# A change to a kernel

A Trainium2 kernel in raw Bass. Each change is traced through the code before it is run; then its result is given, and at the end why.

## The inputs

From the reference program:

~~~python
kernel_name = 'mk_seq_preln_d2_jaxref_r8_1d0784'
~~~

The reference program's inputs, by name, type and shape:

~~~text
L0_attn_x: float32 [2, 1024, 128]
L0_attn_Wq: float32 [128, 128]
L0_attn_Wk: float32 [128, 128]
L0_attn_Wv: float32 [128, 128]
L0_attn_Wo: float32 [128, 128]
L0_attn_W_gamma: float32 [16]
L0_attn_b_gamma: float32 [16]
L0_attn_W_lambda: float32 [16]
L0_attn_b_lambda: float32 [16]
L0_ffn_router_w: float32 [16, 128]
L0_ffn_bias: float32 [16]
L0_ffn_gate_w: float32 [16, 128, 128]
L0_ffn_up_w: float32 [16, 128, 128]
L0_ffn_down_w: float32 [16, 128, 128]
L0_ffn_sh_gate_w: float32 [128, 256]
L0_ffn_sh_up_w: float32 [128, 256]
L0_ffn_sh_down_w: float32 [256, 128]
L1_attn_A: float32 [128, 128]
L1_attn_B: float32 [128, 128]
L1_attn_C: float32 [128, 128]
L1_attn_gamma: float32 [128]
L1_attn_beta: float32 [128]
L1_ffn_q_w: float32 [128, 128]
L1_ffn_q_b: float32 [128]
L1_ffn_k_w: float32 [128, 64]
L1_ffn_k_b: float32 [64]
L1_ffn_v_w: float32 [128, 64]
L1_ffn_v_b: float32 [64]
L1_ffn_o_w: float32 [128, 128]
L1_ffn_o_b: float32 [128]
L1_ffn_router_w: float32 [128, 8]
L1_ffn_router_b: float32 [8]
L1_ffn_w1: float32 [8, 128, 256]
L1_ffn_b1: float32 [8, 256]
L1_ffn_w2: float32 [8, 256, 128]
L1_ffn_b2: float32 [8, 128]
~~~

## The kernel

This version passes the check below. Parts that the changes do not touch are left out, as marked.

~~~python
from contextlib import ExitStack
import concourse.bass as bass
from concourse import mybir
F32 = mybir.dt.float32
I32 = mybir.dt.int32
F16 = mybir.dt.float16
BF16 = mybir.dt.bfloat16
ALU = mybir.AluOpType
ACT = mybir.ActivationFunctionType
AX = mybir.AxisListType.X
B, T, D = 2, 1024, 128
P = 128
NT = B * T // P
TB = T // P
CH = 512
NC = B * T // CH
# ... lines 17 to 19 left out
H3, KPH = 16, 4
LAT = H3 * KPH
E1, TOPK = 8, 2
HG = 4
NHG = H3 // HG
# ... lines 25 to 28 left out
    def __init__(self, eng, sem, base=0):
        self.eng, self.sem, self.base, self.n = eng, sem, base, 0
# ... lines 31 to 40 left out
        link(nc.vector.scalar_tensor_tensor(out=t, in0=x, scalar=-0.5, in1=t, op0=ALU.mult, op1=ALU.mult))
        link(nc.vector.scalar_tensor_tensor(out=y, in0=t, scalar=1.5, in1=y, op0=ALU.add, op1=ALU.mult))
# ... lines 43 to 50 left out
    link(nc.vector.scalar_tensor_tensor(out=cv, in0=dif, scalar=0.25, in1=cv, op0=ALU.mult, op1=ALU.add))
    rsqrt(nc, link, rstd, cv, dif)
def layer_norm(nc, link, dst, src, stats, small, done, n=NT):
    for i in range(n):
        ins = nc.vector.bn_stats(stats[:, i, :], src[:, i, :])
# ... lines 56 to 60 left out
def build(nc, a, out, stage):
    ctx = ExitStack()
    with ctx:
        def sb(name, shape, dt=F32):
            return ctx.enter_context(nc.sbuf_tensor(name, shape, dt))
        def sem(name):
            return ctx.enter_context(nc.semaphore(name))
        banks = ctx.enter_context(nc.psum_tensor("banks", [P, 8, 512], F32))
        ps = [banks[:, i, :] for i in range(8)]
# ... lines 70 to 94 left out
def scoped(nc, own):
    def sb(name, shape, dt=F32):
        return own.enter_context(nc.sbuf_tensor(name, shape, dt))
    def sem(name):
        return own.enter_context(nc.semaphore(name))
    return sb, sem
def gated_recurrence(nc, own, a, m, g, ps):
    sb, sem = scoped(nc, own)
    x, xn, xT, stats, small, ident = (m[k] for k in ("x", "xn", "xT", "stats", "small", "ident"))
# ... lines 104 to 117 left out
    S = sb("S", [P, 2, T])
# ... lines 119 to 126 left out
    k_ps, w_done, S_done, qS_done, o_ps = (sem("a_" + n) for n in ("kps", "w", "S", "qS", "o"))
    def spread(gate):
        return gate.rearrange("p i (h o) -> p (i h) o", o=1).broadcast_to([P, NT * H1, DK])
    with nc.Block() as block:
        @block.sync
        def _(sp):
# ... lines 133 to 135 left out
            for k, name in enumerate(("W_gamma", "b_gamma", "W_lambda", "b_lambda")):
                src = a[name].rearrange("(o h) -> o h", o=1)
# ... lines 138 to 166 left out
        def _(pool):
            pool.wait_ge(ld_w, 48)
            for j in range(DK):
                src = wT[:, 1, j::DK].rearrange("p (h o) -> p h o", o=1).broadcast_to([P, H1, DK])
# ... lines 171 to 182 left out
        def _(pe):
# ... lines 184 to 200 left out
            for c in range(NC):
# ... lines 202 to 207 left out
                for k in range(2):
                    for i in range(4):
                        mm = nc.tensor.transpose(ps[2 * (c % 2) + k][:, P * i:P * i + P],
# ... lines 211 to 217 left out
            def key_column(n):
                if n >= 2:
                    pe.wait_ge(w_done, n - 1)
                for h in range(2):
                    c = T * (n // DK) + CH * h
                    mm = nc.tensor.matmul(ps[2 * (n % 2) + h][:], wk_rep[:, n % DK, :], xT[:, c:c + CH],
# ... lines 224 to 226 left out
            for n in range(B * DK):
# ... lines 228 to 231 left out
                for i in range(TB):
                    mm = nc.tensor.matmul(ps[4 + 2 * b + i // 4][:, P * (i % 4):P * (i % 4) + P],
# ... lines 234 to 237 left out
        def _(ve):
# ... lines 239 to 258 left out
            for k in range(2):
                link(nc.vector.tensor_tensor(gat[:, k], s1[:], bc(2 * k), ALU.mult))
                ins = nc.vector.tensor_tensor(gat[:, k], gat[:, k], bc(2 * k + 1), ALU.add)
# ... lines 262 to 278 left out
            for n in range(B * DK):
                b = n // DK
                ve.wait_ge(k_ps, n + 1)
                for h in range(2):
                    ins = nc.vector.tensor_tensor(w[:, n % 2, CH * h:CH * h + CH],
# ... lines 284 to 297 left out
def turn_tiles(nc, eng, ps, src, ident, ready, turned, first=0):
# ... lines 299 to 301 left out
def grouped_experts(nc, own, a, m, g, ps):
    sb, sem = scoped(nc, own)
    x, xn, xT, stats, small, ident = (m[k] for k in ("x", "xn", "xT", "stats", "small", "ident"))
    wt = sb("b_wt", [P, 2, 3, D])
    rw = sb("b_rw", [P, E0])
    bias = sb("b_bias", [P, E0])
# ... lines 308 to 318 left out
    ld_c, ld_w = sem("b_ld_c"), [sem("b_ld_w0"), sem("b_ld_w1")]
# ... lines 320 to 324 left out
    with nc.Block() as block:
        @block.sync
        def _(sp):
# ... lines 328 to 336 left out
            with nc.sync.Fori(1, W0 // 2) as f:
                for k in range(2):
                    sp.wait_ge(y_ps, f * (2 * NC) + (k - 1) * NC)
                    sp.dma_start(wt[:, k].rearrange("p m c -> p (m c)"),
                                 w[k, bass.ds(f, 1)].rearrange("o r c -> r (o c)")).then_inc(ld_w[k], 16)
        @block.scalar
        def _(act):
            for c in range(NC):
                act.wait_ge(xT_ps, 4 * c + 4)
                nc.scalar.copy(xT[:, CH * c:CH * c + CH], ps[c][:]).then_inc(xT_done, 1)
# ... lines 347 to 356 left out
        def _(pe):
            turn_tiles(nc, pe, ps, xn, ident, xn_done, xT_ps)
            pe.wait_ge(ld_c, 64)
            pe.wait_ge(xT_done, NC)
            for i in range(NT):
                mm = nc.tensor.matmul(ps[4][:, E0 * i:E0 * i + E0], xT[:, P * i:P * i + P], rw[:], start=True, stop=True)
            mm.then_inc(logit, 1)
# ... lines 364 to 370 left out
            def down(k, e, c):
                pe.wait_ge(hu_done, e * NC + (c + 3))
                pe.wait_ge(acc_done, e * NC + (c + 1))
                for i in range(4):
                    mm = nc.tensor.matmul(ps[4 + c % 2][:, P * i:P * i + P], act_[:, c, P * i:P * i + P],
                                          wt[:, k, 2, :], start=True, stop=True)
                mm.then_inc(y_ps, 1)
# ... lines 378 to 391 left out
        def _(ve):
# ... lines 393 to 428 left out
            def silu(e, c):
                ve.wait_ge(th_done, e * NC + (c + 1))
                nc.vector.scalar_tensor_tensor(out=act_[:, c, :], in0=th[:, c % 2, :], scalar=1.0, in1=ps[c % 2][:],
                                               op0=ALU.add, op1=ALU.mult).then_inc(gtmp, 1)
                ve.wait_ge(u_ps, e * NC + (c + 1))
                ve.wait_ge(gtmp, e * NC + (c + 1))
                nc.vector.tensor_tensor(act_[:, c, :], act_[:, c, :], ps[2 + c % 2][:], ALU.mult).then_inc(hu_done, 1)
            def accumulate(e, c):
                ve.wait_ge(y_ps, e * NC + (c + 1))
                for i in range(4 * c, 4 * c + 4):
                    ins = nc.vector.scalar_tensor_tensor(out=x[:, i, :], in0=ps[4 + c % 2][:, P * (i % 4):P * (i % 4) + P],
                                                         scalar=comb[:, i, bass.ds(e, 1)], in1=x[:, i, :],
                                                         op0=ALU.mult, op1=ALU.add)
                ins.then_inc(acc_done, 1)
# ... lines 443 to 462 left out
def gelu_recurrence(nc, own, a, m, g, ps):
    sb, sem = scoped(nc, own)
    x, xn, xT, stats, small, ident = (m[k] for k in ("x", "xn", "xT", "stats", "small", "ident"))
# ... lines 466 to 475 left out
    ld_w, dve, xn_done, xT_ps, xT_done = (sem("c_" + n) for n in ("ldw", "dve", "xn", "xT_ps", "xT"))
    zero, split, h1_done, hf_done, h2_done, z_ps, kept = (sem("c_" + n) for n in
                                                         ("zero", "split", "h1", "hf", "h2", "z", "kept"))
    y_ps, nrm, out_done = sem("c_y"), sem("c_nrm"), sem("c_out")
    xs = xT[:].rearrange("p (b t) -> p t b", b=B)
    with nc.Block() as block:
        @block.sync
        def _(sp):
            for k, name in enumerate(("AT", "BT", "CT")):
                sp.dma_start(wABC[:, k, :], a[name]).then_inc(ld_w, 16)
            for k, name in enumerate(("gamma", "beta")):
                sp.dma_start(gb[:, k, :], a[name].rearrange("(o e) -> o e", o=1).broadcast_to([P, D])).then_inc(ld_w, 16)
        @block.scalar
        def _(act):
            for c in range(NC):
                act.wait_ge(xT_ps, 4 * c + 4)
                nc.scalar.copy(xT[:, CH * c:CH * c + CH], ps[c][:]).then_inc(xT_done, 1)
            nc.scalar.preload_act_table(ACT.Gelu)
            with nc.scalar.Fori(0, T // RING) as r:
                for s in range(RING):
                    if s % HALF == 0:
                        act.wait_ge(kept, r * 2 + (s // HALF + 1))
                    z = ps[4 + 2 * (s // HALF) + s % 2][:, B * (s % HALF // 2):B * (s % HALF // 2) + B]
# ... lines 499 to 502 left out
        def _(pool):
            nc.gpsimd.memset(hall[:, 0, 0:2], 0.0).then_inc(kept, 2)
            with nc.gpsimd.Fori(0, T // RING) as r:
                for k in range(2):
                    pool.wait_ge(hf_done, r * RING + HALF * (k + 1))
                    nc.gpsimd.tensor_copy(hall[:, :, bass.ds(r * RING + k * HALF, HALF)],
                                          hf[:, HALF * k:HALF * k + HALF, :].rearrange("p t b -> p b t")).then_inc(kept, 1)
        @block.tensor
        def _(pe):
# ... lines 512 to 514 left out
            pe.wait_ge(split, 1)
            def inputs(k, par, t0):
                nc.tensor.matmul(ps[4 + 2 * k + par][:, 0:HALF], wABC[:, 1, :], xs[:, bass.ds(t0, HALF // 2, step=2), :],
                                 start=True, stop=True, skip_group_check=True)
            with nc.tensor.Fori(0, T // RING) as r:
                inputs(0, 0, r * RING)
                inputs(0, 1, r * RING + 1)
                for s in range(RING):
                    prev = (s - 1) % RING
                    z = ps[4 + 2 * (s // HALF) + s % 2][:, B * (s % HALF // 2):B * (s % HALF // 2) + B]
                    pe.wait_ge(h1_done, r * RING + (s + 1))
                    nc.tensor.matmul(z, A12[:, 1, :], h1[:, prev, :], start=False, stop=True, skip_group_check=True)
                    nc.tensor.matmul(z, A12[:, 0, :], h1[:, prev, :], start=False, stop=True, skip_group_check=True)
                    pe.wait_ge(h2_done, r * RING + (s + 1))
                    nc.tensor.matmul(z, A12[:, 0, :], h2[:, prev, :], start=False, stop=True,
                                     skip_group_check=True).then_inc(z_ps, 1)
                    if s in (4, 5):
                        inputs(1, s % 2, r * RING + (HALF + s % 2))
            for i in range(NT):
                if i == 0:
                    pe.wait_ge(kept, T // HALF + 2)
                hp = hall[:].rearrange("p b t -> p (b t)")[:, P * i:P * i + P]
                nc.tensor.matmul(ps[i // 4][:, P * (i % 4):P * (i % 4) + P], hp, wABC[:, 2, :],
                                 start=True, stop=True).then_inc(y_ps, 1)
        @block.vector
        def _(ve):
            link = Chain(ve, dve)
            nc.vector.memset(h1[:, RING - 1, :], 0.0).then_inc(h1_done, 1)
            nc.vector.memset(h2[:, RING - 1, :], 0.0).then_inc(h2_done, 1)
            nc.vector.memset(hf[:, RING - 1, :], 0.0).then_inc(zero, 2)
            layer_norm(nc, link, xn, x, stats, small, xn_done)
            ve.wait_ge(ld_w, 80)
            link(nc.vector.tensor_scalar(wABC[:, 0:2], wABC[:, 0:2], ZSCALE, None, ALU.mult))
            link(nc.vector.tensor_copy(A12[:, 0, :], wABC[:, 0, :]))
            link(nc.vector.tensor_copy(A1f[:], A12[:, 0, :]))
            nc.vector.tensor_tensor(A12[:, 1, :], wABC[:, 0, :], A1f[:], ALU.subtract).then_inc(split, 1)
            with nc.vector.Fori(0, T // RING) as r:
                for s in range(RING):
                    ve.wait_ge(hf_done, r * RING + (s + 1))
                    nc.vector.tensor_tensor(h2[:, s, :], hf[:, s, :], h1[:, s, :], ALU.subtract).then_inc(h2_done, 1)
            for i in range(NT):
                ve.wait_ge(y_ps, i + 1 if i % 4 else i + 4)
                ins = nc.vector.bn_stats(stats[:, i, :], ps[i // 4][:, P * (i % 4):P * (i % 4) + P])
            link(ins)
            ln_moments(nc, link, stats, small)
            for i in range(NT):
                ins = nc.vector.tensor_scalar(xn[:, i, :], ps[i // 4][:, P * (i % 4):P * (i % 4) + P],
                                              small[:, 0, i:i + 1], small[:, 1, i:i + 1], ALU.subtract, ALU.mult)
            link(ins)
            whole = lambda k: gb[:, k, :].rearrange("p (o e) -> p o e", o=1).broadcast_to([P, NT, D])
            link(nc.vector.tensor_tensor(xn[:], xn[:], whole(0), ALU.mult))
            link(nc.vector.tensor_tensor(xn[:], xn[:], whole(1), ALU.add))
            link(nc.vector.tensor_tensor(x[:], x[:], xn[:], ALU.add))
def attention_experts(nc, own, a, m, g, ps):
    sb, sem = scoped(nc, own)
    mla = sb("d_mla", [P, B * T])
    with ExitStack() as inner:
        attention(nc, inner, a, m, g, ps, mla)
    gelu_experts(nc, own, a, m, g, ps, mla)
PARTS = 3
# ... lines 575 to 582 stand in the diff
    for h in range(H3):
        for t, parts in enumerate(TERMS):
            for side in range(2):
                for k in range(KPH):
                    sel[side, h, k, h // HG, side, parts[side], h % HG, t * KPH + k] = 1
    return sel.reshape(P, NHG * 2 * PARTS * P)
def attention(nc, own, a, m, g, ps, mla):
    sb, sem = scoped(nc, own)
    x, xn, xT, stats, small, ident = (m[k] for k in ("x", "xn", "xT", "stats", "small", "ident"))
    banks = m["banks"]
    wqk = sb("d_wqk", [P, P])
    wv = sb("d_wv", [P, LAT])
    wo = sb("d_wo", [LAT, D])
    col = sb("d_col", [P, 3 + HG])
    vb = sb("d_vb", [P, LAT])
    sel = sb("d_sel", [P, NHG, 2, PARTS, P], BF16)
# ... lines 599 to 627 stand in the diff
            sp.dma_start(wqk[:], a["wqk"]).then_inc(ld_c, 16)
            sp.dma_start(wv[:], a["wv1"]).then_inc(ld_c, 16)
            sp.dma_start(wo[:], a["wo1"]).then_inc(ld_c, 16)
            sp.dma_start(col[:, 0:1], a["bqk"].rearrange("(p o) -> p o", o=1)).then_inc(ld_c, 16)
            sp.dma_start(col[:, 1:2], a["ob1"].rearrange("(p o) -> p o", o=1)).then_inc(ld_c, 16)
            sp.dma_start(col[:, 2:3 + HG], a["rows"]).then_inc(ld_c, 16)
            sp.dma_start(vb[:], a["vb1"].rearrange("(o e) -> o e", o=1).broadcast_to([P, LAT])).then_inc(ld_c, 16)
            sp.dma_start(sel[:].rearrange("p g s k c -> p (g s k c)"), a["sel"]).then_inc(ld_c, 16)
            sp.dma_start(idb[:], a["identb"]).then_inc(ld_c, 16)
        LOADS = 16 * 9
        @block.scalar
        def _(act):
            for c in range(NC):
                act.wait_ge(xT_ps, 4 * c + 4)
                nc.scalar.copy(xT[:, CH * c:CH * c + CH], ps[c][:]).then_inc(xT_done, 1)
            act.wait_ge(ld_c, LOADS)
            for c in range(NC):
# ... lines 645 to 682 stand in the diff
            for c in range(NC):
                act.wait_ge(mla_ps, c + 1)
                nc.scalar.activation(mla[:, CH * c:CH * c + CH], ps[4 + c][:], ACT.Identity, bias=col[:, 1:2]).then_inc(fin, 1)
        @block.gpsimd
        def _(pool):
            nc.gpsimd.memset(vs[:], 1.0).then_inc(vs_done, 1)
# ... lines 689 to 706 stand in the diff
            pe.wait_ge(ld_c, LOADS)
            for c in range(NC):
                pe.wait_ge(xT_done, c + 1)
                nc.tensor.matmul(ps[4 + c][:], wqk[:], xT[:, CH * c:CH * c + CH], start=True, stop=True).then_inc(qk_ps, 1)
# ... lines 711 to 813 stand in the diff
                pe.wait_ge(aoT_done, c + 1)
                nc.tensor.matmul(ps[4 + c][:], wo[:], aoT[:, CH * c:CH * c + CH], start=True, stop=True).then_inc(mla_ps, 1)
# ... lines 816 to 880 stand in the diff
    x, ident = m["x"], m["ident"]
    wt = sb("e_wt", [P, 2, 4, D])
    b1 = sb("e_b1", [P, 2 * E1])
    b1e = sb("e_b1e", [P, 2, 2])
    b2 = sb("e_b2", [E1, D])
    rw = sb("e_rw", [P, E1])
    rb = sb("e_rb", [P, E1])
    low = sb("e_low", [P, E1, E1])
    rank = sb("e_rank", [P, 2, NT, E1 * E1])
    rk = sb("e_rk", [P, NT, E1])
    pr = sb("e_pr", [P, NT, E1])
    tot = sb("e_tot", [P, NT])
    combT = sb("e_combT", [E1, B * T])
    act_ = sb("e_act", [P, 2, 2, CH])
    ld_c, ld_w = sem("e_ld_c"), [sem("e_ld_w0"), sem("e_ld_w1")]
    b_cur = sem("e_b_cur")
    dve, logit, arg, ex_done, comb_done = (sem("e_" + n) for n in ("dve", "logit", "arg", "ex", "comb"))
    cT_ps, cT_done, b_ps, h_ps, act_done, y_ps, acc_done = (sem("e_" + n) for n in
                                                           ("cT_ps", "cT", "b_ps", "h", "act", "y", "acc"))
    with nc.Block() as block:
        @block.sync
        def _(sp):
            w = a["moe1"].rearrange("(f k) r c -> k f r c", k=2)
            for k in range(2):
                sp.dma_start(wt[:, k].rearrange("p m c -> p (m c)"), w[k, 0]).then_inc(ld_w[k], 16)
            for dst, src in ((rw[:], a["router1"]), (b1[:], a["b1T"]), (b2[:], a["b2"]),
                             (rb[:], a["rb1"].rearrange("(o e) -> o e", o=1).broadcast_to([P, E1])),
                             (low[:].rearrange("p i j -> p (i j)"),
                              a["low_1"].rearrange("(o e) -> o e", o=1).broadcast_to([P, E1 * E1]))):
                sp.dma_start(dst, src).then_inc(ld_c, 16)
            with nc.sync.Fori(1, E1 // 2) as f:
                for k in range(2):
                    sp.wait_ge(y_ps, f * (2 * NC) + ((k - 1) * NC + 2))
                    sp.dma_start(wt[:, k].rearrange("p m c -> p (m c)"),
                                 w[k, bass.ds(f, 1)].rearrange("o r c -> r (o c)")).then_inc(ld_w[k], 16)
        @block.scalar
        def _(act):
# ... lines 918 to 920 left out
            for c in range(NC):
                act.wait_ge(cT_ps, 4 * c + 4)
                nc.scalar.copy(combT[:, CH * c:CH * c + CH], ps[4 + c % 2][0:E1, :]).then_inc(cT_done, 1)
            nc.scalar.preload_act_table(ACT.Gelu)
            with nc.scalar.Fori(0, E1 // 2) as f:
              for k in range(2):
                e = f * 2 + k
                nc.scalar.copy(b1e[:, k], b1[:, bass.ds(e * 2, 2)]).then_inc(b_cur, 1)
                act.wait_ge(b_cur, e + 1)
                for c in range(NC):
                    act.wait_ge(y_ps, e * NC + (c + 1))
                    for h in range(2):
                        act.wait_ge(h_ps, e * (2 * NC) + (2 * c + h + 1))
                        nc.scalar.activation(act_[:, c % 2, h, :], ps[2 * (c % 2) + h][:], ACT.Gelu,
                                             bias=b1e[:, k, h:h + 1]).then_inc(act_done, 1)
        @block.tensor
        def _(pe):
            pe.wait_ge(ld_c, 80)
            for i in range(NT):
                mm = nc.tensor.matmul(ps[6][:, E1 * i:E1 * i + E1], mla[:, P * i:P * i + P], rw[:], start=True, stop=True)
            mm.then_inc(logit, 1)
# ... lines 942 to 948 left out
            for i in range(NT):
                c = i // 4
                mm = nc.tensor.matmul(ps[c][:, P * (i % 4):P * (i % 4) + P], combT[:, P * i:P * i + P], b2[:],
                                      start=True, stop=True)
            mm.then_inc(b_ps, 1)
            pe.wait_ge(acc_done, 2)
            def up(k, e, c):
                if k or c >= 2:
                    pe.wait_ge(act_done, e * (2 * NC) + 2 * (c - 1))
                for h in range(2):
                    nc.tensor.matmul(ps[2 * (c % 2) + h][:], wt[:, k, h, :], mla[:, CH * c:CH * c + CH],
                                     start=True, stop=True).then_inc(h_ps, 1)
            def down(k, e, c):
                pe.wait_ge(act_done, e * (2 * NC) + (2 * c + 2))
                pe.wait_ge(acc_done, e * NC + (c + 1))
                for i in range(4):
                    for h in range(2):
                        mm = nc.tensor.matmul(ps[4 + c % 2][:, P * i:P * i + P], act_[:, c % 2, h, P * i:P * i + P],
                                              wt[:, k, 2 + h, :], start=(h == 0), stop=(h == 1))
                mm.then_inc(y_ps, 1)
            with nc.tensor.Fori(0, E1 // 2) as f:
# ... lines 970 to 981 left out
        def _(ve):
# ... lines 983 to 986 left out
            ve.wait_ge(ld_c, 80)
# ... lines 988 to 991 left out
            nc.vector.tensor_tensor(pr[:], pr[:], wide(tot[:], E1), ALU.subtract).then_inc(arg, 1)
# ... lines 993 to 1003 left out
            nc.vector.tensor_tensor(pr[:], pr[:], wide(tot[:], E1), ALU.mult).then_inc(comb_done, 1)
            ve.wait_ge(b_ps, 1)
            for c in range(NC):
                xs = x[:, 4 * c:4 * c + 4, :].rearrange("p i d -> p (i d)")
                ins = nc.vector.tensor_tensor(xs, xs, ps[c][:], ALU.add)
            ins.then_inc(acc_done, 2)
            ve.wait_ge(acc_done, 2)
            with nc.vector.Fori(0, E1) as e:
                for c in range(NC):
                    ve.wait_ge(y_ps, e * NC + (c + 3))
                    for i in range(4 * c, 4 * c + 4):
                        ins = nc.vector.scalar_tensor_tensor(out=x[:, i, :], in0=ps[4 + c % 2][:, P * (i % 4):P * (i % 4) + P],
                                                             scalar=pr[:, i, bass.ds(e, 1)], in1=x[:, i, :],
                                                             op0=ALU.mult, op1=ALU.add)
                    ins.then_inc(acc_done, 1)
_STAGE = 4
def kernel(**inputs):
# ... lines 1021 to 1025 left out
    arrays = {
# ... lines 1027 to 1037 left out
        "rows": np.stack([np.tile(np.isin(np.arange(32), MAX_ROW + np.arange(PARTS)), HG)]
# ... lines 1039 to 1058 left out
~~~

## The check

Each version is built for the chip and then run in the instruction-level simulator with its race detector on. The run must end, and the outputs must be finite and agree with the reference within bounds. A version can fail by a data race, a semaphore race, a deadlock, NaN or inf, wrong values, a read of memory that it has not written, or a refusal by the build. The simulator fills memory that was never written with NaN and refuses most reads of bytes that still belong to an earlier tile. The race detector takes semaphore waits and drains, with what follows from them, as order. Queue order serves between TensorE's matmuls and transposes, except in the row-tile case below; on another engine it does not order a compute instruction's write after an earlier compute instruction's read, whatever the distance. It also counts as data races, when nothing orders them, two engines on one PSUM bank and 32-partition quadrant, reads included; two matmuls from different row tiles of one tiling mode into one bank and quadrant; and two Pool instructions in which different Q7 cores both read or both write the same 16 partitions, the cores being counted from each operand's start partition. A wait on an engine's compute instruction covers its earlier compute instructions. Most reads of SBUF or PSUM bytes last written under another tensor's name are refused, padding included.

## Change 1, to the kernel above

~~~diff
--- before.py
+++ after.py
@@ -575,8 +575,13 @@
 TERMS = ((0, 0), (0, 1), (1, 0), (1, 1), (0, 2), (2, 0))
 MAX_ROW = len(TERMS) * KPH
 GROUPS = B * NHG
-K_AT, Q_AT = 1, 3
 UNITS = HG * TB
+AHEAD = 4
+PIECES = 4
+PIECE = T // PIECES
+TURN_AT = 6
+MAX_AT = UNITS - 2
+READ = 2 * PIECES
 def selections():
     import numpy as np
     sel = np.zeros((2, H3, KPH, NHG, 2, PARTS, HG, 32), np.float32)
@@ -599,29 +604,40 @@
     idb = sb("d_idb", [P, P], BF16)
     qk = sb("d_qk", [P, B * T])
     part = sb("d_part", [P, PARTS, B * T], BF16)
-    vall = sb("d_vall", [P, NT, H3, KPH])
+    vall = sb("d_vall", [P, GROUPS, TB, HG, KPH])
     vs = sb("d_vs", [P, 2, TB, HG, 32])
-    kall = sb("d_kall", [P, T], BF16)
+    rows = sb("d_rows", [P, 2, GROUPS, T], BF16)
     km = sb("d_km", [P, 2, HG, T], BF16)
-    qs = sb("d_qs", [P, T], BF16)
-    qm = sb("d_qm", [P, T], BF16)
+    qh = sb("d_qh", [P, 2, HG, T], BF16)
+    qm = sb("d_qm", [P, 2, T], BF16)
     mx = sb("d_mx", [P, 2, TB, HG])
-    mtop = sb("d_mtop", [P, 2, TB, HG])
+    mtop = sb("d_mtop", [P, TB, HG])
     mrow = sb("d_mrow", [P, TB, HG, 32], BF16)
     NE = 2 * HG
     ex = sb("d_ex", [P, NE, T])
     ot = sb("d_ot", [P, T])
     rs = sb("d_rs", [P, TB, HG])
     ao = sb("d_ao", [P, NT, LAT])
-    aoT = sb("d_aoT", [LAT, B * T])
+    aoT = xT[0:LAT]
     ld_c, dve, xn_done, xT_ps, xT_done = (sem("d_" + n) for n in ("ldc", "dve", "xn", "xT_ps", "xT"))
     qk_ps, qk_done, split, v_ps, v_done, hs_in = (sem("d_" + n) for n in ("qk_ps", "qk", "split", "v_ps", "v", "hs"))
-    k_ps, k_out, q_ps, q_out, km_done, vs_done = (sem("d_" + n) for n in ("k_ps", "k_out", "q_ps", "q_out", "km", "vs"))
+    r_ps, r_out, km_done, qh_done, vs_done = (sem("d_" + n) for n in ("r_ps", "r_out", "km", "qh", "vs"))
     s_ps, s_max, m_done, qm_ps, qm_out = (sem("d_" + n) for n in ("s_ps", "smax", "m", "qm_ps", "qm_out"))
     e_ps, e_done, pv, ot_done, ot_ps, ao_done = (sem("d_" + n) for n in ("e_ps", "e", "pv", "ot", "ot_ps", "ao"))
     aoT_ps, aoT_done, mla_ps, fin = (sem("d_" + n) for n in ("aoT_ps", "aoT", "mla_ps", "fin"))
     ready, mdve, rs_done = sem("d_ready"), sem("d_mdve"), sem("d_rs")
     aov = ao[:].rearrange("p (b s) (g c) -> p b g s c", b=B, g=NHG)
+    SPREADS = [(n, side, h) for n in range(GROUPS) for side in (1, 0) for h in range(2)]
+    def bank_of(i):
+        return ps[2 + i % 6]
+    def groups(engine, body):
+        body(0, 0, False, 2)
+        body(1, 1, True, 2)
+        with engine.Fori(1, GROUPS // 2 - 1) as f:
+            for k in range(2):
+                body(f * 2 + k, k, True, 2)
+        body(GROUPS - 2, 0, True, 1)
+        body(GROUPS - 1, 1, True, 0)
     with nc.Block() as block:
         @block.sync
         def _(sp):
@@ -645,38 +661,37 @@
                 act.wait_ge(qk_ps, c + 1)
                 nc.scalar.activation(qk[:, CH * c:CH * c + CH], ps[4 + c][:], ACT.Identity, bias=col[:, 0:1]).then_inc(qk_done, 1)
             nc.scalar.preload_act_table(ACT.Exp)
-            def k_rows(n):
+            for i, (n, side, h) in enumerate(SPREADS):
+                act.wait_ge(r_ps, i + 1)
+                dst = rows[:, side, n, CH * h:CH * h + CH]
+                if side:
+                    nc.scalar.activation(dst, bank_of(i)[:], ACT.Identity, bias=col[:, 2:3]).then_inc(r_out, 1)
+                else:
+                    nc.scalar.copy(dst, bank_of(i)[:]).then_inc(r_out, 1)
+            def q_rows(n, k):
                 for h in range(2):
-                    act.wait_ge(k_ps, n * 2 + (h + 1))
-                    nc.scalar.activation(kall[:, CH * h:CH * h + CH], ps[h][:], ACT.Identity,
-                                         bias=col[:, 2:3]).then_inc(k_out, 1)
-            def q_rows(n, dst, made, taken):
-                for h in range(2):
-                    act.wait_ge(made, n * 2 + (h + 1))
-                    nc.scalar.copy(dst[:, CH * h:CH * h + CH], ps[h][:]).then_inc(taken, 1)
-            def group(n, more):
+                    act.wait_ge(qm_ps, n * 2 + (h + 1))
+                    nc.scalar.copy(qm[:, k, CH * h:CH * h + CH], ps[h][:]).then_inc(qm_out, 1)
+            def take_outputs(n, h):
+                act.wait_ge(pv, n * (TB * PIECES) + (READ + (TB - 1) * PIECES + 2 * (h + 1)))
+                nc.scalar.copy(ot[:, CH * h:CH * h + CH], ps[6 + h][:]).then_inc(ot_done, 1)
+            def group(n, k, before, after):
                 for u in range(UNITS):
                     act.wait_ge(e_ps, n * UNITS + (u + 1))
                     if u % HG == 0:
-                        act.wait_ge(pv, n * TB + (u // HG + 1))
-                    nc.scalar.activation(ex[:, (u % NE), :], banks[:, 2 + 2 * (u % 2):4 + 2 * (u % 2), :].rearrange("p k c -> p (k c)"),
+                        act.wait_ge(pv, n * (TB * PIECES) + ((u // HG - 2) * PIECES + PIECES + READ))
+                    nc.scalar.activation(ex[:, u % NE, :], banks[:, 2 + 2 * (u % 2):4 + 2 * (u % 2), :].rearrange("p k c -> p (k c)"),
                                          ACT.Exp, scale=0.5).then_inc(e_done, 1)
-                    if more and u == K_AT + 1:
-                        k_rows(n + 1)
-                    if more and u == Q_AT + 1:
-                        q_rows(n + 1, qs, q_ps, q_out)
-                act.wait_ge(pv, n * TB + (TB + 2))
-                nc.scalar.copy(ot[:], banks[:, 6:8, :].rearrange("p k c -> p (k c)")).then_inc(ot_done, 1)
-                if more:
-                    q_rows(n + 1, qm, qm_ps, qm_out)
-            k_rows(0)
-            q_rows(0, qs, q_ps, q_out)
-            q_rows(0, qm, qm_ps, qm_out)
-            with nc.scalar.Fori(0, GROUPS // 2 - 1) as f:
-                for k in range(2):
-                    group(f * 2 + k, True)
-            group(GROUPS - 2, True)
-            group(GROUPS - 1, False)
+                    if before and u in (2, 3):
+                        if u == 2:
+                            act.wait_ge(ot_ps, n)
+                        take_outputs(n - 1, u - 2)
+                    if after and u == MAX_AT:
+                        q_rows(n + 1, 1 - k)
+            q_rows(0, 0)
+            groups(nc.scalar, group)
+            for h in range(2):
+                take_outputs(GROUPS - 1, h)
             for c in range(NC):
                 act.wait_ge(aoT_ps, 4 * c + 4)
                 nc.scalar.copy(aoT[:, CH * c:CH * c + CH], ps[c][0:LAT, :]).then_inc(aoT_done, 1)
@@ -689,18 +704,34 @@
             nc.gpsimd.memset(mrow[:].rearrange("p s h c -> p (s h c)"), 0.0).then_inc(ready, 1)
             pool.wait_ge(xn_done, NT)
             nc.gpsimd.tensor_tensor(x[:], x[:], xn[:], ALU.add).then_inc(hs_in, 1)
-            pool.wait_ge(v_done, NT // 4)
+            def one_head_rows(dst, side, n, done):
+                for hh in range(HG):
+                    src = rows[:, side, bass.ds(n, 1), :].rearrange("p o t -> p (o t)")
+                    nc.gpsimd.tensor_tensor(dst[:, hh, :], src, col[:, 3 + hh:4 + hh].broadcast_to([P, T]), ALU.mult).then_inc(done, 1)
+            def values_of(n, k):
+                src = vall[:, bass.ds(n, 1)].rearrange("p o s h k -> p (o s) h k")
+                nc.gpsimd.tensor_copy(vs[:, k, :, :, 0:KPH], src).then_inc(vs_done, 1)
+            pool.wait_ge(ld_c, LOADS)
+            pool.wait_ge(r_out, 4)
+            one_head_rows(km[:, 0], 1, 0, km_done)
+            pool.wait_ge(r_out, 8)
+            one_head_rows(qh[:, 1], 0, 1, qh_done)
+            pool.wait_ge(v_done, B)
             pool.wait_ge(vs_done, 1)
-            vv = vall[:].rearrange("p (b s) (g h) k -> p b g s (h k)", b=B, g=NHG)
-            with nc.gpsimd.Fori(0, B) as b:
-                with nc.gpsimd.Fori(0, NHG // 2) as hp:
-                    for k in range(2):
-                        n = b * NHG + hp * 2 + k
-                        pool.wait_ge(ot_done, n + 1)
-                        for h in range(HG):
-                            src = vv[:, bass.ds(b, 1), bass.ds(hp * 2 + k, 1), :, KPH * h:KPH * h + KPH]
-                            ins = nc.gpsimd.tensor_copy(vs[:, k, :, h, 0:KPH], src.rearrange("p a c s k -> p (a c s) k"))
-                        ins.then_inc(vs_done, 1)
+            values_of(0, 0)
+            def group(n, k, more):
+                if more:
+                    pool.wait_ge(s_ps, n * (2 * UNITS) + 2 * UNITS)
+                    one_head_rows(qh[:, k], 0, n + 2, qh_done)
+                pool.wait_ge(e_ps, n * UNITS + 1)
+                one_head_rows(km[:, 1 - k], 1, n + 1, km_done)
+                pool.wait_ge(pv, n * (TB * PIECES) + (READ + 1))
+                values_of(n + 1, 1 - k)
+            pool.wait_ge(r_out, len(SPREADS))
+            with nc.gpsimd.Fori(0, GROUPS // 2 - 1) as f:
+                for k in range(2):
+                    group(f * 2 + k, k, True)
+            group(GROUPS - 2, 0, False)
         @block.tensor
         def _(pe):
             turn_tiles(nc, pe, ps, xn, ident, xn_done, xT_ps)
@@ -711,103 +742,115 @@
             for i in range(NT):
                 nc.tensor.matmul(ps[i // 8][:, LAT * (i % 8):LAT * (i % 8) + LAT], xT[:, P * i:P * i + P], wv[:],
                                  start=True, stop=True).then_inc(v_ps, 1)
-            pe.wait_ge(v_done, NT // 4)
-            pe.wait_ge(split, 1)
-            pe.wait_ge(ready, 1)
-            def select(bank, hg, side, b, h, stop):
+            pe.wait_ge(qk_done, NC)
+            def spread(i):
+                n, side, h = SPREADS[i]
+                c = (n // NHG) * T + CH * h
+                if i >= 6:
+                    pe.wait_ge(r_out, i - 5)
                 for k in range(PARTS):
-                    mm = nc.tensor.matmul(bank[:], sel[:, bass.ds(hg, 1), side, k, :].rearrange("p o c -> p (o c)"),
-                                          part[:, k, bass.ds(b * T + CH * h, CH)],
-                                          start=(k == 0), stop=(k == PARTS - 1 and stop), skip_group_check=True)
-                return mm
-            def k_select(n):
-                if not isinstance(n, int) or n:
-                    pe.wait_ge(ao_done, n)
+                    if i < 4:
+                        pe.wait_ge(split, PARTS * (c // CH) + k + 1)
+                    mm = nc.tensor.matmul(bank_of(i)[:], sel[:, n % NHG, side, k, :], part[:, k, c:c + CH],
+                                          start=(k == 0), stop=(k == PARTS - 1))
+                mm.then_inc(r_ps, 1)
+            def scores(n, k, u):
                 for h in range(2):
-                    select(ps[h], n % NHG, 1, n // NHG, h, True).then_inc(k_ps, 1)
-            def q_select(n):
-                pe.wait_ge(k_out, n * 2 + 2)
+                    if not isinstance(n, int) or n or u:
+                        pe.wait_ge(s_max, n * (2 * UNITS) + (2 * u + h - 1))
+                    nc.tensor.matmul(ps[h][:], qh[:, k, u % HG, P * (u // HG):P * (u // HG) + P],
+                                     rows[:, 1, bass.ds(n, 1), CH * h:CH * h + CH].rearrange("p o t -> p (o t)"),
+                                     start=True, stop=True).then_inc(s_ps, 1)
+            def scores_after(n, k, u, after):
+                if u + AHEAD < UNITS:
+                    if after >= 1:
+                        scores(n + 1, 1 - k, u + AHEAD)
+                elif after >= 2:
+                    if u + AHEAD == UNITS:
+                        pe.wait_ge(qh_done, n * HG + 3 * HG)
+                    scores(n + 2, k, u + AHEAD - UNITS)
+            def q_and_max(n, seen):
+                pe.wait_ge(m_done, n + 1)
+                pe.wait_ge(s_max, seen)
                 for h in range(2):
-                    select(ps[h], n % NHG, 0, n // NHG, h, True).then_inc(q_ps, 1)
-            def scores(n, k, u):
-                st, hh = u // HG, u % HG
-                if u == 0:
-                    pe.wait_ge(q_out, n * 2 + 2)
-                if st == 0:
-                    pe.wait_ge(km_done, n * HG + (hh + 1))
-                for h in range(2):
-                    if 2 * u + h >= 2:
-                        pe.wait_ge(s_max, n * (2 * UNITS) + (2 * u + h - 1))
-                    nc.tensor.matmul(ps[h][:], qs[:, P * st:P * st + P], km[:, k, hh, CH * h:CH * h + CH],
-                                     start=True, stop=True).then_inc(s_ps, 1)
-            def q_and_max(n):
-                pe.wait_ge(m_done, n + 1)
-                for h in range(2):
-                    select(ps[h], n % NHG, 0, n // NHG, h, False)
+                    nc.tensor.matmul(ps[h][:], idb[:], rows[:, 0, bass.ds(n, 1), CH * h:CH * h + CH].rearrange("p o t -> p (o t)"),
+                                     start=True, stop=False, skip_group_check=True)
                     for i in range(4):
                         st = 4 * h + i
                         mm = nc.tensor.matmul(ps[h][:, P * i:P * i + P], mrow[:, st].rearrange("p h c -> p (h c)"), idb[:],
                                               start=False, stop=True, skip_group_check=True)
                     mm.then_inc(qm_ps, 1)
-                pe.wait_ge(qm_out, n * 2 + 2)
-            def exps(n, k, u):
+            def weights(n, k, u):
                 tt, hh = u // HG, u % HG
-                if u >= 2:
+                if not isinstance(n, int) or n or u >= 2:
                     pe.wait_ge(e_done, n * UNITS + (u - 1))
                 for h in range(2):
                     mm = nc.tensor.matmul(ps[2 + 2 * (u % 2) + h][:], km[:, k, hh, P * tt:P * tt + P],
-                                          qm[:, CH * h:CH * h + CH], start=True, stop=True)
+                                          qm[:, k, CH * h:CH * h + CH], start=True, stop=True)
                 mm.then_inc(e_ps, 1)
-            def values(n, k, tt):
-                pe.wait_ge(e_done, n * UNITS + HG * (tt + 1))
-                for h in range(2):
-                    for hh in range(HG):
-                        mm = nc.tensor.matmul(ps[6 + h][32 * hh:32 * hh + 32, :], vs[:, k, tt, hh, :],
-                                              ex[:, (HG * tt + hh) % NE, CH * h:CH * h + CH],
-                                              start=(tt == 0), stop=(tt == TB - 1),
-                                              tile_position=(0, 32 * hh), skip_group_check=True)
+            def values(n, k, v):
+                tt, piece = v // PIECES, v % PIECES
+                if piece == 0:
+                    pe.wait_ge(e_done, n * UNITS + HG * (tt + 1))
+                c = PIECE * piece
+                for hh in range(HG):
+                    mm = nc.tensor.matmul(ps[6 + c // CH][32 * hh:32 * hh + 32, c % CH:c % CH + PIECE], vs[:, k, tt, hh, :],
+                                          ex[:, (HG * tt + hh) % NE, c:c + PIECE],
+                                          start=(tt == 0), stop=(tt == TB - 1),
+                                          tile_position=(0, 32 * hh), skip_group_check=True)
                 mm.then_inc(pv, 1)
-            LAG = 2
-            def group(n, k, more):
-                pe.wait_ge(vs_done, n + 2)
-                if more:
-                    done = 0
-                for u in range(UNITS + LAG):
-                    if u < UNITS:
-                        exps(n, k, u)
-                    if u % HG == LAG - 1 and u > HG:
-                        if u // HG == 1:
-                            pe.wait_ge(ot_done, n + 2)
-                        values(n, k, u // HG - 1)
-                    if more:
-                        if u == K_AT:
-                            k_select(n + 1)
-                        if u == Q_AT:
-                            q_select(n + 1)
-                        if Q_AT < u:
-                            upto = min(UNITS, (u - Q_AT) * UNITS // (UNITS + LAG - 1 - Q_AT))
-                            while done < upto:
-                                scores(n + 1, 1 - k, done)
-                                done += 1
-                if more:
-                    q_and_max(n + 1)
-                else:
-                    pe.wait_ge(ao_done, n + 1)
-                pe.wait_ge(ot_done, n + 3)
+            def turn_outputs(n, seen):
+                pe.wait_ge(ot_done, n * 2 + 2)
+                pe.wait_ge(s_max, seen)
                 for i in range(TB):
                     mm = nc.tensor.transpose(ps[i // 4][:, P * (i % 4):P * (i % 4) + P], ot[:, P * i:P * i + P], ident[:])
                 mm.then_inc(ot_ps, 1)
-            k_select(0)
-            q_select(0)
+            def group(n, k, before, after):
+                seen = lambda u: n * (2 * UNITS) + (2 * UNITS + 2 * (u + AHEAD))
+                for u in range(UNITS):
+                    if u == 0:
+                        pe.wait_ge(qm_out, n * 2 + 2)
+                        pe.wait_ge(km_done, n * HG + HG)
+                    weights(n, k, u)
+                    if before and u < PIECES:
+                        values(n - 1, 1 - k, UNITS - PIECES + u)
+                    if u == PIECES:
+                        pe.wait_ge(vs_done, n + 2)
+                    if u >= PIECES:
+                        if before and u in (PIECES, PIECES + 2):
+                            pe.wait_ge(ot_done, n * 2 - 1 + (u - PIECES) // 2)
+                        values(n, k, u - PIECES)
+                    if before and u == TURN_AT:
+                        turn_outputs(n - 1, seen(u) if after else GROUPS * 2 * UNITS)
+                    if before and u == TURN_AT and after:
+                        pe.wait_ge(ao_done, n)
+                    if u == MAX_AT + 1 and after:
+                        pe.wait_ge(qm_out, n * 2 + 4)
+                    scores_after(n, k, u, after)
+                    if u == MAX_AT and after:
+                        q_and_max(n + 1, seen(u + 1) if after == 2 else GROUPS * 2 * UNITS)
+            for i in range(4):
+                spread(i)
+            pe.wait_ge(qh_done, HG)
+            pe.wait_ge(v_done, B)
+            done = 4
             for u in range(UNITS):
                 scores(0, 0, u)
-            q_and_max(0)
-            with nc.tensor.Fori(0, GROUPS // 2 - 1) as f:
-                for k in range(2):
-                    group(f * 2 + k, k, True)
-            group(GROUPS - 2, 0, True)
-            group(GROUPS - 1, 1, False)
-            pe.wait_ge(ao_done, B * NHG + 1)
+                while done < len(SPREADS) and done < 4 + (u + 1):
+                    spread(done)
+                    done += 1
+            pe.wait_ge(qh_done, 2 * HG)
+            pe.wait_ge(ready, 1)
+            for u in range(AHEAD):
+                scores(1, 1, u)
+            q_and_max(0, 2 * (UNITS + AHEAD))
+            pe.wait_ge(r_out, len(SPREADS))
+            groups(nc.tensor, group)
+            for v in range(UNITS - PIECES, UNITS):
+                values(GROUPS - 1, 1, v)
+            pe.wait_ge(ao_done, GROUPS - 1)
+            turn_outputs(GROUPS - 1, GROUPS * 2 * UNITS)
+            pe.wait_ge(ao_done, GROUPS)
             for i in range(NT):
                 nc.tensor.transpose(ps[i // 4][0:LAT, P * (i % 4):P * (i % 4) + P], ao[:, i, :], ident[:]).then_inc(aoT_ps, 1)
             for c in range(NC):
@@ -816,65 +859,74 @@
         @block.vector
         def _(ve):
             link = Chain(ve, dve)
-            nc.vector.memset(rs[:], 0.0).then_inc(pv, 2)
-            nc.vector.memset(ot[:, 0:2], 0.0).then_inc(ot_done, 2)
-            nc.vector.memset(ao[:, 0, 0:2], 0.0).then_inc(ao_done, 1)
+            nc.vector.memset(rs[:], 0.0).then_inc(pv, READ)
             layer_norm(nc, link, xn, x, stats, small, xn_done)
-            ve.wait_ge(qk_done, NC)
-            for k in range(PARTS):
-                link(nc.vector.tensor_copy(part[:, k, :], qk[:]))
-                if k < PARTS - 1:
-                    link(nc.vector.tensor_tensor(qk[:], qk[:], part[:, k, :], ALU.subtract))
-            nc.vector.memset(mx[:], 0.0).then_inc(split, 1)
-            ve.wait_ge(ld_c, LOADS)
-            for c in range(NT // 4):
-                ve.wait_ge(v_ps, NT)
-                nc.vector.tensor_tensor(vall[:, 4 * c:4 * c + 4].rearrange("p i h k -> p i (h k)"),
-                                        ps[c // 2][:, LAT * 4 * (c % 2):LAT * 4 * (c % 2) + LAT * 4].rearrange("p (i e) -> p i e", i=4),
-                                        vb[:].rearrange("p (o e) -> p o e", o=1).broadcast_to([P, 4, LAT]),
-                                        ALU.add).then_inc(v_done, 1)
+            for c in range(NC):
+                ve.wait_ge(qk_done, c + 1)
+                at = slice(CH * c, CH * c + CH)
+                for k in range(PARTS):
+                    nc.vector.tensor_copy(part[:, k, at], qk[:, at]).then_inc(split, 1)
+                    if k < PARTS - 1:
+                        ve.wait_ge(split, PARTS * c + k + 1)
+                        link(nc.vector.tensor_tensor(qk[:, at], qk[:, at], part[:, k, at], ALU.subtract))
+                if c == 0:
+                    for b in range(B):
+                        ve.wait_ge(v_ps, NT)
+                        nc.vector.tensor_tensor(vall[:, NHG * b:NHG * b + NHG].rearrange("p g s h k -> p s g (h k)"),
+                                                ps[b][:].rearrange("p (s g e) -> p s g e", s=TB, g=NHG),
+                                                vb[:].rearrange("p (o g e) -> p o g e", o=1, g=NHG).broadcast_to([P, TB, NHG, HG * KPH]),
+                                                ALU.add).then_inc(v_done, 1)
+                if c == 1:
+                    ve.wait_ge(ld_c, LOADS)
+                    ve.wait_ge(r_out, 4)
+                    for hh in range(HG):
+                        nc.vector.tensor_scalar(qh[:, 0, hh, :], rows[:, 0, 0, :], col[:, 3 + hh:4 + hh], None,
+                                                ALU.mult).then_inc(qh_done, 1)
             NM = 6
-            def maxima(n, k):
-                ve.wait_ge(k_out, n * 2 + 2)
-                for hh in range(HG):
-                    nc.vector.tensor_scalar(km[:, k, hh, :], kall[:], col[:, 3 + hh:4 + hh], None, ALU.mult).then_inc(km_done, 1)
-                for u in range(UNITS):
-                    for h in range(2):
-                        ve.wait_ge(s_ps, n * (2 * UNITS) + (2 * u + h + 1))
-                        nc.vector.tensor_reduce(mx[:, h, u // HG, u % HG:u % HG + 1], ps[h][:], AX, ALU.max).then_inc(s_max, 1)
-                ve.wait_ge(s_max, (n + 1) * (2 * UNITS))
+            def maximum(n, u):
+                for h in range(2):
+                    ve.wait_ge(s_ps, n * (2 * UNITS) + (2 * u + h + 1))
+                    nc.vector.tensor_reduce(mx[:, h, u // HG, u % HG:u % HG + 1], ps[h][:], AX, ALU.max).then_inc(s_max, 1)
+            def maxima_to_rows(n, after):
+                ve.wait_ge(s_max, n * (2 * UNITS) + 2 * UNITS)
                 mlink = Chain(ve, mdve, n * NM)
-                mlink(nc.vector.tensor_tensor(mtop[:, 0], mx[:, 0], mx[:, 1], ALU.max))
-                mlink(nc.vector.tensor_scalar(mtop[:, 0], mtop[:, 0], -1.0, None, ALU.mult))
+                mlink(nc.vector.tensor_tensor(mtop[:], mx[:, 0], mx[:, 1], ALU.max))
+                mlink(nc.vector.tensor_scalar(mtop[:], mtop[:], -1.0, None, ALU.mult))
                 for p in range(PARTS):
                     at = mrow[:, :, :, MAX_ROW + p]
                     if p < PARTS - 1:
-                        mlink(nc.vector.tensor_copy(at, mtop[:, 0]))
-                        mlink(nc.vector.tensor_tensor(mtop[:, 0], mtop[:, 0], at, ALU.subtract))
+                        mlink(nc.vector.tensor_copy(at, mtop[:]))
+                        mlink(nc.vector.tensor_tensor(mtop[:], mtop[:], at, ALU.subtract))
                     else:
-                        nc.vector.tensor_copy(at, mtop[:, 0]).then_inc(m_done, 1)
+                        nc.vector.tensor_copy(at, mtop[:]).then_inc(m_done, 1)
                 assert mlink.n == NM
             def outputs(n):
                 ve.wait_ge(ot_ps, n + 1)
-                for h in range(2):
-                    o = ps[h][:].rearrange("p (s q c) -> p s q c", s=4, q=HG)
-                    ins = nc.vector.reciprocal(rs[:, 4 * h:4 * h + 4, :], o[:, :, :, KPH])
-                ins.then_inc(rs_done, 1)
+                o = banks[:, 0:2, :].rearrange("p b (s q c) -> p (b s) q c", s=4, q=HG)
+                nc.vector.reciprocal(rs[:], o[:, :, :, KPH]).then_inc(rs_done, 1)
                 ve.wait_ge(rs_done, n + 1)
-                for h in range(2):
-                    o = ps[h][:].rearrange("p (s q c) -> p s q c", s=4, q=HG)
-                    for q in range(HG):
-                        dst = aov[:, bass.ds(n // NHG, 1), bass.ds(n % NHG, 1), 4 * h:4 * h + 4, KPH * q:KPH * q + KPH]
-                        ins = nc.vector.tensor_tensor(dst.rearrange("p a c s k -> p (a c s) k"), o[:, :, q, 0:KPH],
-                                                      rs[:, 4 * h:4 * h + 4, q:q + 1].broadcast_to([P, 4, KPH]), ALU.mult)
-                ins.then_inc(ao_done, 1)
-            maxima(0, 0)
-            with nc.vector.Fori(0, GROUPS // 2 - 1) as f:
-                for k in range(2):
-                    maxima(f * 2 + (k + 1), 1 - k)
-                    outputs(f * 2 + k)
-            maxima(GROUPS - 1, 1)
-            outputs(GROUPS - 2)
+                dst = aov[:, bass.ds(n // NHG, 1), bass.ds(n % NHG, 1), :, :]
+                nc.vector.tensor_tensor(dst.rearrange("p a c s (q k) -> p (a c s) q k", q=HG), o[:, :, :, 0:KPH],
+                                        rs[:].rearrange("p s (q o) -> p s q o", o=1).broadcast_to([P, TB, HG, KPH]),
+                                        ALU.mult).then_inc(ao_done, 1)
+            def group(n, k, before, after):
+                for u in range(UNITS):
+                    if before and u == TURN_AT:
+                        outputs(n - 1)
+                    if u + AHEAD < UNITS:
+                        if after >= 1:
+                            maximum(n + 1, u + AHEAD)
+                    elif after >= 2:
+                        maximum(n + 2, u + AHEAD - UNITS)
+                    if u + AHEAD == UNITS - 1 and after:
+                        maxima_to_rows(n + 1, after)
+            ve.wait_ge(ready, 1)
+            for u in range(UNITS):
+                maximum(0, u)
+            maxima_to_rows(0, 1)
+            for u in range(AHEAD):
+                maximum(1, u)
+            groups(nc.vector, group)
             outputs(GROUPS - 1)
 def gelu_experts(nc, own, a, m, g, ps, mla):
     sb, sem = scoped(nc, own)
~~~

### Trace

1. The diff, hunk by hunk.
   - Constants: `AHEAD` 4, `PIECES` 4, `PIECE` 256, `TURN_AT` 6, `MAX_AT` 30, `READ` 8. `UNITS` is 32, `GROUPS` is 8.
   - Buffers: `rows`, `qh`, a wider `qm` and a relaid `vall` come in. `kall` and `qs` go. `aoT` becomes `xT[0:LAT]`. `r_ps`, `r_out` and `qh_done` are new, and `groups` drives every engine.
   - ACT: the spreads are evacuated once, then `group` with `take_outputs` and `q_rows`.
   - Pool: `one_head_rows` and `values_of`.
   - PE: `spread`, `scores`, `q_and_max`, `weights`, `values` in pieces, `turn_outputs`. Banks 0-1 hold scores and turns, 2-5 weights, 6-7 values.
   - DVE: per-chunk split, `maximum`, `maxima_to_rows`, `outputs`. The initial increments of `ot_done` and `ao_done` go, and that of `pv` becomes 8.

2. Space. The attention tensors total about 150 KiB per partition (`rows` 32, `ex` 32, `km` 16, `qh` 16, `part` 12, `qk` 8, `vs` 8, `sel` 6, the rest smaller). With `mla`, `x`, `xn` and `xT` at 8 KiB each this is about 183 KiB, well under the 208 KiB that the Trainium skill gives on its SBUF page.

3. Are the parts written before `spread` reads them? Spreads 0 to 3 wait `split` up to 6, which is chunks 0 and 1. Spread 4 reads chunk 0, already covered. Spread 16 is the first with n=4, on chunk 2; it comes after `scores(0, 0, 12)`, which waited `s_max`. DVE issues its maxima after chunk 3's splits, so that wait covers them. Bank reuse: spread i waits `r_out` i-5, which is the evacuation of spread i-6. Closed.

4. Can the two writers of `qh_done` meet one wait? DVE adds 4 after `r_out` 4. Pool adds its next 4 after `r_out` 8, which needs spreads 4 to 7, and PE issues those only after `pe.wait_ge(qh_done, HG)`. The increments are ordered. Pool's `group(n)` brings the count to 4n+12, matching `n * HG + 3 * HG`.

5. Scores and maxima. In group n the PE issues units 4 to 31 of n+1, then 0 to 3 of n+2; DVE takes the same order. `q_and_max(n+1)` at u=30 waits `seen(31)` = 64n+134 = 64(n+2)+6, exactly the units 0 to 2 issued by then. ACT evacuates at u=30 and PE waits `qm_out` 2n+4 before the score of u=31. `turn_outputs(n-1)` at u=6 waits 64n+84, ten units of n+1, which is also exact. Banks 0 and 1 are handed over cleanly.

6. `km` and `vs`. Pool rewrites `km[:, 1-k]` after `e_ps` 32n+1; PE's earlier weights of n-1 are covered by that increment. `values_of(n+1, 1-k)` waits `pv` 32n+9, the first piece of group n, issued after the last piece of n-1. Both slots are free when rewritten.

7. `ex` slots. ACT at u=0 waits `pv` 32n+4: with the initial 8, that is tt=6 of group n-1. At u=4 it waits 32n+8, all of n-1. At n=0 the waits of 4 and 8 are met by the memset alone, which precedes any PE value increment. No cycle here.

8. Output hand-over, group 0. `body(0, 0, False, 2)` has `before` false, so no `take_outputs` and no `turn_outputs` run in it on any engine. At its end `ot_done` is 0 and `ot_ps` is 0. The only increment of `ot_ps` is `mm.then_inc(ot_ps, 1)` inside `turn_outputs`; no memset primes it. DVE agrees with a zero start: `outputs(n)` waits `ot_ps` n+1.

9. Output hand-over, group 1 on ACT. `body(1, 1, True, 2)` runs exps 0, 1 and 2. At u=2 the code reads `if u == 2:` then `act.wait_ge(ot_ps, n)`, that is `ot_ps` >= 1. Only after it comes `take_outputs(0, 0)`, whose copy increments `ot_done` to 1. Which instruction can raise `ot_ps` to 1? `turn_outputs(0)`, and nothing else.

10. Group 1 on PE. At u=4 it executes `pe.wait_ge(ot_done, n * 2 - 1 + (u - PIECES) // 2)`, which is `ot_done` >= 1, before `values(1, 1, 0)`. At u=6, still later on the same queue, `turn_outputs(0, ...)` first waits `ot_done` >= 2. The `ot_done` increments come only from ACT's `take_outputs`, since DVE's memset on `ot` is removed.
    So ACT waits for `ot_ps` 1 ahead of its `ot_done` increments, and PE waits for `ot_done` 1 ahead of its `ot_ps` increment. Neither queue can pass.

11. Could an earlier increment break it? The final `turn_outputs(GROUPS - 1, ...)` lies after all groups on PE, behind the blocked wait. DVE stops on `ot_ps` at its own u=6. Protecting the previous read of `ot` would need only the turn of n-2, a count of n-1; the line asks for n. For n=1 the cycle is certain on every schedule.

12. One further place. `values` with tt=0 issues piece 0 with `start=True` on columns 0:256 of bank 6, then piece 1 with `start=True` on 256:512 of the same bank and quadrants. The Trainium skill's PSUM page states that such a start clears the written-bits over the whole 2 KiB bank for those quadrants, so at tt=1 piece 0 would overwrite tt=0's sum. That would lose one eighth of the keys for half the queries. It would show only in outputs of a run that ends.

13. Weighing. The circular wait of steps 9 and 10 stops the run in group 1, before any attention output is read from banks 6-7. The overwrite in step 12 would give finite wrong numbers, but the run does not get there. No data race was found in the parts executed before. The forecast is a deadlock between the scalar and tensor queues over `ot_ps` and `ot_done`.

Verdict before the run: it deadlocks (chance of passing: 3 in 100).

### Result

The version deadlocked.

~~~text
DeadlockException: Deadlock detected!
simulate(): machine quiescent with 17 timeline(s) still parked — deadlock:
  core 0 I-2812: parked on SemWait { wait: SyncWait { sync_type: semaphore, id: 188, ant_name: Some("d_ot_ps"), wait_mode: sem_ge_imm, wait_value: Some(1), wait_reg: None }, receive_overhead_ns: 4 }
  core 0 I-4282: parked on SemWait { wait: SyncWait { sync_type: semaphore, id: 187, ant_name: Some("d_ot"), wait_mode: sem_ge_imm, wait_value: Some(1), wait_reg: None }, receive_overhead_ns: 12 }
  core 0 I-7022: parked on SemWait { wait: SyncWait { sync_type: semaphore, id: 179, ant_name: Some("d_s_ps"), wait_mode: sem_ge_imm, wait_value: Some(145), wait_reg: None }, receive_overhead_ns: 7 }
[cut]
~~~

## Trying a fix

Steps 9 and 10 found it: I-2812 is ACT on `d_ot_ps` 1, I-4282 is PE on `d_ot` 1. I-7022 is DVE: `d_s_ps` 145 is unit 8 of group 2, stuck behind PE's u=4. The count must become n-1; step 12's two starts per bank need mending too.

~~~diff
--- before.py
+++ after.py
@@ -685,5 +685,5 @@
                     if before and u in (2, 3):
                         if u == 2:
-                            act.wait_ge(ot_ps, n)
+                            act.wait_ge(ot_ps, n - 1)
                         take_outputs(n - 1, u - 2)
                     if after and u == MAX_AT:
@@ -793,8 +793,8 @@
                 if piece == 0:
                     pe.wait_ge(e_done, n * UNITS + HG * (tt + 1))
-                c = PIECE * piece
-                for hh in range(HG):
-                    mm = nc.tensor.matmul(ps[6 + c // CH][32 * hh:32 * hh + 32, c % CH:c % CH + PIECE], vs[:, k, tt, hh, :],
-                                          ex[:, (HG * tt + hh) % NE, c:c + PIECE],
+                h = piece // 2
+                for hh in range(2 * (piece % 2), 2 * (piece % 2) + 2):
+                    mm = nc.tensor.matmul(ps[6 + h][32 * hh:32 * hh + 32, :], vs[:, k, tt, hh, :],
+                                          ex[:, (HG * tt + hh) % NE, CH * h:CH * h + CH],
                                           start=(tt == 0), stop=(tt == TB - 1),
                                           tile_position=(0, 32 * hh), skip_group_check=True)
~~~

In group 1 ACT now waits for 0 and raises `ot_done`; later groups wait for the turn of n-2, the last reader of `ot`. Each piece becomes two heads over a full bank, so each `start=True` covers its own quadrant once. Pieces 0 and 1 still fill bank 6, pieces 2 and 3 bank 7, and `pv` counts stay. The waits of later groups recount cleanly; the remaining risk is in code never reached before. Chance of passing: 85 in 100.

The patched version passed the check.

The run confirms that the cycle is gone and that the two edits together pass; neither was tested alone, so step 12's fault is not proven by a run, and the patched version was not run on a chip. This is a cure. The `n - 1` wait adds no order: the `pv` wait in `take_outputs(n - 1, 0)` already follows `turn_outputs(n - 2)` on PE. So the count did not have to become n-1: dropping the wait on `ot_ps` would keep the same order. Pieces are now head pairs, not column ranges, and `PIECE` is unused.

## Why change 1 failed

The rule comes from the code: where, within one Block, one engine overwrites a buffer that another engine reads, the waits before the overwrite must cover the last read of its old contents, directly or through another semaphore, and none may need an event that itself needs the overwrite. `take_outputs(n - 1)` overwrites `ot`, last read by `turn_outputs(n - 2)`, which is count n-1. Before the change ACT's copy into `ot` had no wait on `ot_ps`, and PE turned `ot` in the same group.

A second rule covers step 12: while a sum in a bank and quadrant still has matmuls to add, no other matmul may start there, even on other columns. The kernel before the change kept it with one full-bank matmul per head.

A chip would hang too: the code's waits are unsatisfiable, a cause of hangs that the Trainium skill's page on debugging hangs lists (not run).

The trace in hindsight. The forecast was right, and steps 8 to 10 decided it.

Step 11 is false in "DVE stops on `ot_ps` at its own u=6": 145 = 2·64 + 2·8 + 0 + 1, so DVE stops at its u=4 on `s_ps`, in `maximum(2, 8)`. Step 1 is false in "`groups` drives every engine": only ACT, PE and DVE call `groups`, while Pool runs its own `Fori` and then `group(GROUPS - 2, 0, False)`. Neither slip touches the verdict.

Step 12's second fault follows from the code and the Trainium skill's PSUM page, but no run shows it. The patched version lacks it: each head writes a full bank in its own 32-partition quadrant, so in each group there is one start per bank and quadrant.

To carry over. When a change moves a buffer's evacuation into the next group and drops the priming increments, list for the first such group each engine's waits in queue order, and check that the waits before a reuse cover the last read of the old contents and that none asks for the read of the data about to be written.
